# A change to a kernel

A Trainium2 kernel in raw Bass. Each change is traced through the code before it is run; then its result is given, and at the end why.

## The inputs

The reference program's inputs, by name, type and shape:

~~~text
x: float32 [6250, 256]
src: int32 [100000]
dst: int32 [100000]
L0_gnn_Wq: float32 [256, 256]
L0_gnn_bq: float32 [256]
L0_gnn_Wk: float32 [256, 256]
L0_gnn_bk: float32 [256]
L0_gnn_Wv: float32 [256, 256]
L0_gnn_bv: float32 [256]
L0_gnn_Wo: float32 [256, 256]
L0_gnn_bo: float32 [256]
L0_gnn_W1: float32 [256, 512]
L0_gnn_b1: float32 [512]
L0_gnn_W2: float32 [512, 256]
L0_gnn_b2: float32 [256]
L0_gnn_bn1_g: float32 [256]
L0_gnn_bn1_b: float32 [256]
L0_gnn_bn2_g: float32 [256]
L0_gnn_bn2_b: float32 [256]
L1_gnn_w1: float32 [256, 512]
L1_gnn_b1: float32 [512]
L1_gnn_eps1: float32 []
L1_gnn_w2: float32 [512, 512]
L1_gnn_b2: float32 [512]
L1_gnn_eps2: float32 []
L1_gnn_w3: float32 [512, 256]
L1_gnn_b3: float32 [256]
L1_gnn_eps3: float32 []
~~~

## The kernel

This version passes the check below. Parts that the changes do not touch are left out, as marked.

~~~python
import concourse.bass as bass
from concourse import mybir
from contextlib import ExitStack
# ... lines 4 to 9 stand in the diff
ACT = mybir.ActivationFunctionType
AX = mybir.AxisListType
N = 6250
E = 100000
D = 256
HEADS = 8
DH = D // HEADS
DFF = 512
HID = 512
P = 128
NB = 125
BLOCKS = N // NB
PAIRS = BLOCKS // 2
# ... lines 23 to 25 left out
T = 17
RE = T * P
TW = D + HEADS
EPP = 800
EP = E // EPP
REC = 4
# ... lines 32 to 36 left out
GD = 5
GB = NB // GD
CODES = BLOCKS * GD
CAP = 128
ROW = 16
ROWS = CAP // ROW
# ... lines 43 to 45 left out
CHUNKS_G = 5
# ... lines 47 to 54 stand in the diff
        held = engine.alloc_register(f"wait_value{next(WAIT_REGISTERS)}")
# ... lines 56 to 61 left out
        self.engine, self.sem, self.n = engine, sem, 0
    def step(self, instruction):
        self.n += 1
        instruction.then_inc(self.sem, 1)
        self.engine.wait_ge(self.sem, self.n)
    def restart(self):
        if self.n:
            self.engine.sem_clear(self.sem)
        self.n = 0
def build(nc, x, src, dst, Wq, bq, Wk, bk, Wv, bv, Wo, bo, W1, b1, W2, b2, g1, be1, g2, be2,
# ... lines 72 to 74 left out
    table1 = nc.dram_tensor("table1", (N, D), F32).ap()
    table2 = nc.dram_tensor("table2", (N, HID), F32).ap()
    table3 = nc.dram_tensor("table3", (N, D), F32).ap()
    x1 = nc.dram_tensor("x1", (N, D), F32).ap()
    pairs = nc.dram_tensor("pair_records", (E // ROW + ROWS, 2 * ROW), F32).ap()
    group_info = nc.dram_tensor("group_info", (BLOCKS, GB, 2), F32).ap()
    adjacency = nc.dram_tensor("adjacency", (DENSE, P, BLOCKS * NB), BF16).ap()
    spare = nc.dram_tensor("spare", (16, P), F32).ap()
    spare_rows = iter(range(16))
    with ExitStack() as ctx:
# ... lines 85 to 93 stand in the diff
        identity = sb("identity", [P, P])
        identity_bf = sb("identity_bf", [P, P], BF16)
        column = sb("column", [P, NB])
# ... lines 97 to 99 left out
        eps_ln = sb("eps_ln", [P, 1])
        eps_bn = sb("eps_bn", [P, 1])
        first_edge = sb("first_edge", [1, BLOCKS + 1], I32)
# ... lines 103 to 118 stand in the diff
        bnT = sb("bnT", [P, 4, 2])
        c1T = sb("c1T", [P, 4])
        one_eps = sb("one_eps", [P, 3])
# ... lines 122 to 127 stand in the diff
        wo_sb = early_sb("wo_sb", [P, 2, D])
        wf1_sb = early_sb("wf1_sb", [P, 2, DFF])
        wf2_sb = early_sb("wf2_sb", [P, 4, D])
        def phase_semaphores(phase):
# ... lines 132 to 135 left out
            def sem(name):
                taken.append(nc.alloc_semaphore(name))
                return taken[-1]
            phase.callback(clear)
            return sem
        def first_store(engine, stored):
            n = next(spare_rows)
            engine.dma_start(spare[n:n + 1, :], identity[0:1, :]).then_inc(stored, 16)
        def block_rows(table, b):
# ... lines 145 to 152 stand in the diff
            dst_loaded = sem("dst_loaded")
# ... lines 154 to 169 left out
            pair_stored = sem("pair_stored")
# ... lines 171 to 190 stand in the diff
            block_bf = early_tile("block_bf", [EP, EPP], BF16)
            local_bf = early_tile("local_bf", [EP, EPP], BF16)
            src_f = early_tile("src_f", [EP, EPP])
# ... lines 194 to 208 left out
            def _(sp):
# ... lines 210 to 212 left out
                with nc.allow_non_contiguous_dma("one neighbour per partition"):
                    sp.dma_start(dst_int[1:EP, 0:1], dst_rows[0:EP - 1, EPP - 1:EPP]).then_inc(dst_loaded, 16)
                    sp.dma_start(dst_int[0:EP - 1, EPP + 1:EPP + 2], dst_rows[1:EP, 0:1]).then_inc(dst_loaded, 16)
                sp.dma_start(src_int, src.rearrange("(p e) -> p e", e=EPP)).then_inc(src_loaded, 16)
                for n, w in enumerate((Wq, Wk, Wv)):
# ... lines 218 to 228 stand in the diff
                sp.dma_start(edges[E:E + RE, :].rearrange("(p e) c -> p (e c)", e=T),
                             tail.bitcast(I32).rearrange("p e c -> p (e c)")).then_inc(records_stored, 16)
                sp.wait_ge(pair_made, 1)
                sp.dma_start(pairs[0:E // ROW, :].rearrange("(p r) c -> p (r c)", p=EP),
                             pair_all.rearrange("p e c -> p (e c)")).then_inc(pair_stored, 16)
# ... lines 234 to 366 left out
        with ExitStack() as phase:
# ... lines 368 to 371 left out
            pair_ready, pair_summed, summed_read = sem("d_pair_ready"), sem("d_pair_summed"), sem("d_summed_read")
            stage_stored = [sem(f"d_stage_stored{k}") for k in range(2)]
# ... lines 374 to 386 stand in the diff
            block = phase.enter_context(nc.Block())
# ... lines 388 to 407 left out
            def _(dve):
                order = InOrder(dve, dve_order)
                dve.wait_ge(made, 2)
                for c in range(CHUNKS_G):
# ... lines 412 to 415 left out
                    dve.tensor_scalar(flat[:, 1, :], fetched[0:CHUNK, c, :, 1], group_sb[:, c, 1:2], None, ALU.subtract).then_inc(lists_ready, 1)
# ... lines 417 to 426 stand in the diff
                def copy_lists(c):
                    act.wait_ge(lists_turned, c + 1)
                    act.activation(lists[:, c, :, :].rearrange("p k g -> p (k g)"), banks[7][:, 0:2 * CHUNK], ACT.Copy).then_inc(lists_copied, 1)
# ... lines 430 to 441 left out
            def _(pe):
                for c in range(CHUNKS_G):
# ... lines 444 to 449 left out
                    for d in range(c * PER_CHUNK, (c + 1) * PER_CHUNK):
                        for h, (g0, g1) in enumerate(HALVES):
# ... lines 452 to 454 left out
# ... lines 455 to 462 stand in the diff
                return [sem(f"{name}{s}") for s in range(2)]
            def tiles(name, shape):
                return [phase.enter_context(nc.sbuf_tensor(f"{name}{s}", shape, F32)) for s in range(2)]
# ... lines 466 to 470 left out
            x_sb, norm, row = tiles("x_sb", [NB, D]), tiles("norm", [NB, D]), tiles("row", [NB, TW])
# ... lines 472 to 557 left out
        with ExitStack() as phase:
            sem = phase_semaphores(phase)
            def pair(name):
                return [sem(f"a_{name}{s}") for s in range(2)]
            def tiles(name, shape, dt=F32):
                return [phase.enter_context(nc.sbuf_tensor(f"a_{name}{s}", shape, dt)) for s in range(2)]
# ... lines 564 to 575 left out
# ... lines 576 to 582 stand in the diff
            biasT, scanned = tiles("biasT", [HEADS, P]), tiles("scanned", [HEADS, P + 1])
            ends, ends_parts = tiles("ends", [P, T, HEADS]), tiles("ends_parts", [P, 3, T, HEADS + 1], BF16)
            run_max, run_m, node_m = tiles("run_max", [NB, HEADS]), tiles("run_m", [NB, HEADS]), tiles("node_m", [NB, HEADS])
# ... lines 586 to 1033 left out
        with ExitStack() as phase:
            sem = phase_semaphores(phase)
            def pair(name):
                return [sem(f"f_{name}{s}") for s in range(2)]
# ... lines 1038 to 1094 left out
            def _(pe):
# ... lines 1096 to 1111 left out
                with pe.Fori(0, UNIT_PAIRS) as i:
                    up(1, i)
                    down(0, i)
# ... lines 1115 to 1121 stand in the diff
                return [sem(f"g_{name}{s}") for s in range(2)]
            def tiles(name, shape):
                return [phase.enter_context(nc.sbuf_tensor(f"g_{name}{s}", shape, F32)) for s in range(2)]
            variance_ready, spread_ready = sem("g_variance"), sem("g_spread")
            x_loaded, x_used, normed, turned = pair("x_loaded"), pair("x_used"), pair("normed"), pair("turned")
            var_ready, std_ready = pair("var_ready"), pair("std_ready")
# ... lines 1128 to 1135 stand in the diff
            @block.sync
# ... lines 1137 to 1188 left out
            def _(act):
# ... lines 1190 to 1193 left out
                def deviation(s, i):
                    act.wait_ge(var_ready[s], i + 1)
# ... lines 1196 to 1202 stand in the diff
                    rectify(0, i)
                    deviation(0, i + 1)
                    rectify(1, i)
                deviation(1, PAIRS - 1)
                rectify(0, PAIRS - 1)
                rectify(1, PAIRS - 1)
            @block.gpsimd
# ... lines 1210 to 1224 stand in the diff
                    for s in range(2):
                        pe.wait_ge(normed[s], i + 1)
# ... lines 1227 to 1232 stand in the diff
            k_tiles = D // P
            with ExitStack() as phase:
                sem = phase_semaphores(phase)
                def pair(name):
                    return [sem(f"l{n}_{name}{s}") for s in range(2)]
                def tiles(name, shape, dt=F32, count=2):
                    return [phase.enter_context(nc.sbuf_tensor(f"l{n}_{name}{s}", shape, dt)) for s in range(count)]
                QUARTERS = [(0, 4), (4, 8), (8, 12), (12, T)]
# ... lines 1241 to 1249 stand in the diff
                product, hidden_product, hidden_ready = pair("product"), pair("hidden_product"), pair("hidden_ready")
                result_ready, stored = pair("result_ready"), pair("stored")
                dve_order = sem(f"dve_order{6 + n}")
                few_loaded, few_gathered, few_ready, few_used = (pair("few_loaded"), pair("few_gathered"), pair("few_ready"),
# ... lines 1254 to 1280 stand in the diff
                    for b in range(BLOCKS, BLOCKS + 3):
                        step(b)
                block = phase.enter_context(nc.Block())
# ... lines 1284 to 1298 left out
                    return engine.snap(reg, min_val=0, max_val=E)
# ... lines 1300 to 1305 stand in the diff
                            sp.wait_ge(few_used[k.t], few_of(sp, few[k.t]) + 1)
                            sp.dma_start(few_record[k.t][:, :], edges[bass.ds(at, OV), :]).then_inc(few_loaded[k.t], 16)
                            sp.reg_add(few[k.t], few[k.t], 1)
                    def load_records(k):
# ... lines 1310 to 1313 left out
                        with sp.Fori(lo, hi, RE) as at:
                            sp.wait_ge(round_gathered[k.t], count_of(sp, rounds[k.t]) + 1)
                            sp.dma_start(record[k.t][:, :, :].rearrange("p j c -> p (j c)"),
                                         edges[bass.ds(at, RE), :].rearrange("(p j) c -> p (j c)", j=T)).then_inc(record_loaded[k.t], 16)
                            sp.reg_add(rounds[k.t], rounds[k.t], 1)
# ... lines 1319 to 1331 stand in the diff
                    def gather_few(k):
                        lo, hi = edge_range(pool, k)
                        with pool.Fori(lo, hi, OV) as at:
# ... lines 1335 to 1359 left out
                def _(dve):
                    order = InOrder(dve, dve_order)
# ... lines 1362 to 1369 stand in the diff
# ... lines 1370 to 1378 left out
                    def onehots(k):
# ... lines 1380 to 1383 left out
                        with dve.Fori(lo, hi, RE) as at:
                            before = count_of(dve, rounds[k.t])
                            dve.wait_ge(record_loaded[k.t], before * 16 + 16)
# ... lines 1387 to 1395 stand in the diff
                        s = k.s
# ... lines 1397 to 1404 stand in the diff
                            dve.wait_ge(x1_loaded[s], (k.i + 1) * 16)
                            dve.wait_ge(stored[s], (k.i + 1) * 16)
                            order.step(dve.tensor_tensor(result[s][:, :], z[s][:, :], x1_sb[s][:, :], ALU.add))
                            dve.sem_inc(result_ready[s], 1)
                            dve.sem_inc(x1_used[s], 1)
# ... lines 1410 to 1430 stand in the diff
                                       ACT.Copy).then_inc(zT_ready[k.s], 1)
                    def rectify(k):
# ... lines 1433 to 1436 left out
                    def store(k):
                        s = k.s
                        if not last_layer:
                            act.wait_ge(product[s], k.i + 1)
                            act.wait_ge(stored[s], (k.i + 1) * 16)
# ... lines 1442 to 1451 stand in the diff
                def _(pe):
                    rounds, few = counters(pe, "pe_r"), counters(pe, "pe_f")
                    for s in range(2):
                        pe.sem_inc(quarters_used[s], NQ)
                        pe.sem_inc(round_gathered[s], 1)
# ... lines 1457 to 1475 stand in the diff
                                pe.wait_ge(few_gathered[k.t], before * 16 + 16)
                                pe.matmul(total, few_onehot[k.t][:, :], few_rows[k.t][:, :], start=False, stop=False,
                                          skip_group_check=True).then_inc(few_used[k.t], 1)
# ... lines 1479 to 1507 left out
                    def down(k):
                        pe.wait_ge(hidden_ready[k.s], k.i * 4 + 4)
                        pe.wait_ge(result_ready[k.s], k.i + 1)
                        for c in range(4):
                            last = pe.matmul(product_ps[k.s][0:NB, 0:width], hiddenT[k.s][:, c, :], w2_sb[:, c, :],
# ... lines 1513 to 1521 stand in the diff
                sem = phase_semaphores(phase)
                def pair(name):
                    return [sem(f"l{n}_{name}{s}") for s in range(2)]
                def tiles(name, shape):
                    return [phase.enter_context(nc.sbuf_tensor(f"l{n}_{name}{s}", shape, F32)) for s in range(2)]
# ... lines 1527 to 1532 left out
                own_loaded, own_used, sum_turned, zT_ready = pair("own_loaded"), pair("own_used"), pair("sum_turned"), pair("zT_ready")
                product, result_ready, stored = pair("product"), pair("result_ready"), pair("stored")
# ... lines 1535 to 1540 stand in the diff
                def over_steps(engine, stages):
                    def step(b, j=0):
                        for stage, lag in stages:
                            if 0 <= b - lag < BLOCKS:
                                stage((b - lag) % 2, j + (b - lag) // 2)
                    for b in range(4):
                        step(b)
                    with engine.Fori(0, PAIRS - 2) as j:
                        step(4, j)
                        step(5, j)
                    for b in range(BLOCKS, BLOCKS + 3):
                        step(b)
# ... lines 1553 to 1564 left out
# ... lines 1565 to 1570 stand in the diff
                            with sp.Fori(lo, hi, RE) as at:
                                sp.wait_ge(round_gathered[s], count_of(sp, rounds[s]) + 1)
                                sp.dma_start(record[s][:, :, :].rearrange("p j c -> p (j c)"),
                                             edges[bass.ds(at, RE), :].rearrange("(p j) c -> p (j c)", j=T)).then_inc(record_loaded[s], 16)
# ... lines 1575 to 1595 left out
# ... lines 1596 to 1601 stand in the diff
                    def rounds_of(s, b):
                        lo, hi = edge_range(dve, b)
                        with dve.Fori(lo, hi, RE) as at:
                            before = count_of(dve, rounds[s])
                            dve.wait_ge(record_loaded[s], before * 16 + 16)
# ... lines 1607 to 1615 stand in the diff
                        dve.wait_ge(sums_ready[s], i + 1)
                        dve.wait_ge(own_loaded[s], (i + 1) * 16)
# ... lines 1618 to 1633 left out
                    finish(1, PAIRS - 1)
                @block.scalar
# ... lines 1636 to 1656 stand in the diff
                        pe.sem_inc(sum_turned[s], 1)
                    def rounds_of(s, i):
                        rows = gathered[s].rearrange("p (j c) -> p j c", c=w)
# ... lines 1660 to 1694 left out
def kernel(**inputs):
# ... lines 1696 to 1700 left out
    for name in _INS:
# ... lines 1702 to 1705 left out
        args.append(nc.dram_tensor(f"in_{name}", a.shape, mybir.dt.from_np(a.dtype), kind="ExternalInput").ap())
    args.append(nc.dram_tensor("out_0", (N, D), F32, kind="ExternalOutput").ap())
# ... lines 1708 to 1710 left out
~~~

## The check

Each version is built for the chip and then run in the instruction-level simulator with its race detector on. The run must end, and the outputs must be finite and agree with the reference within bounds. A version can fail by a data race, a semaphore race, a deadlock, NaN or inf, wrong values, a read of memory that it has not written, or a refusal by the build. The simulator fills memory that was never written with NaN and refuses most reads of bytes that still belong to an earlier tile.

## Change 1, to the kernel above

~~~diff
--- before.py
+++ after.py
@@ -4,6 +4,7 @@
 import itertools
 from collections import namedtuple
 F32 = mybir.dt.float32
+F32R = mybir.dt.float32r
 BF16 = mybir.dt.bfloat16
 I32 = mybir.dt.int32
 ALU = mybir.AluOpType
@@ -47,8 +48,11 @@
 PER_CHUNK = CHUNK // GB
 DENSE = BLOCKS // 2
 HIST = 200
-PARTS = [(0, 13), (13, 26), (26, 38), (38, 50)]
-PART = 13
+PARTS = [(0, 9), (9, 18), (18, 26), (26, 34), (34, 42), (42, 50)]
+PART = 9
+RING = 3
+PIECE = 4
+HIGH = -4096
 WAIT_REGISTERS = itertools.count()
 def wait_apart(engine, sem, value, least):
     if not isinstance(value, int):
@@ -85,9 +89,8 @@
         def sb(name, shape, dt=F32):
             return ctx.enter_context(nc.sbuf_tensor(name, shape, dt))
         banks = [ctx.enter_context(nc.psum_tensor(f"bank{n}", [P, 512], F32)) for n in range(8)]
-        arena = sb("arena", [P, 2 * N + BLOCKS * D])
-        hT = arena[:, 0:2 * N].rearrange("p (k n) -> p k n", k=2)
-        rows_sb = arena[0:NB, 2 * N:2 * N + BLOCKS * D].rearrange("p (b c) -> p b c", c=D)
+        arena = sb("arena", [P, 2 * N])
+        hT = arena[:, :].rearrange("p (k n) -> p k n", k=2)
         onehot = [sb(f"onehot{s}", [P, T, NB]) for s in range(2)]
         record = [sb(f"record{s}", [P, T, REC], I32) for s in range(2)]
         relative = [sb(f"relative{s}", [P, T]) for s in range(2)]
@@ -103,16 +106,10 @@
         dense_ends = sb("dense_ends", [1, 2, BLOCKS], I32)
         group_sb = sb("group_sb", [CHUNK, CHUNKS_G, 2])
         group_rows = sb("group_rows", [P, CHUNKS_G, ROWS], I32)
-        stats = sb("stats", [P, 2, BLOCKS, 6])
         moments = sb("moments", [P, 2, 2])
         gain = sb("gain", [P, 2])
         shift = sb("shift", [P, 2])
         spread = sb("spread", [P, 2])
-        w1_sb = sb("w1_sb", [P, 2, HID])
-        w2_sb = sb("w2_sb", [P, 4, HID])
-        w3_sb = sb("w3_sb", [P, 4, D])
-        c2_sb = sb("c2_sb", [NB, HID])
-        c3_sb = sb("c3_sb", [NB, D])
         boT = sb("boT", [P, 2])
         b1T = sb("b1T", [P, 4])
         b2T = sb("b2T", [P, 2])
@@ -122,6 +119,7 @@
         early = ctx.enter_context(ExitStack())
         def early_sb(name, shape, dt=F32):
             return early.enter_context(nc.sbuf_tensor(name, shape, dt))
+        stats = early_sb("stats", [P, 2, BLOCKS, 6])
         scores = early_sb("scores", [NB, BLOCKS, HEADS])
         wqkv_sb = early_sb("wqkv_sb", [P, 2, 3 * D])
         bqkv_sb = early_sb("bqkv_sb", [NB, 3 * D])
@@ -145,8 +143,6 @@
             return table[bass.ds(b * NB, NB), :]
         def node_columns(k, b):
             return hT[:, k, bass.ds(b * NB, NB)]
-        def rows_of(b):
-            return rows_sb[:, bass.ds(b, 1), :].rearrange("p o c -> p (o c)")
         with ExitStack() as phase:
             sem = phase_semaphores(phase)
             loaded = sem("weights_loaded")
@@ -171,20 +167,24 @@
             info_made = sem("info_made")
             info_stored = sem("info_stored")
             info_loaded = sem("info_loaded")
+            first, second = arena[:, :], phase.enter_context(nc.sbuf_tensor("scratch", [P, 11600], F32))[:, :]
+            def part_of(at, n):
+                return first[:, at:at + n] if at + n <= 2 * N else second[:, at - 2 * N:at - 2 * N + n]
             def piece(at, n):
-                return arena[0:EP, at:at + n]
-            classes = [piece(k * (BLOCKS + GB) * HIST // 2, (BLOCKS + GB) * HIST // 2).bitcast(BF16).rearrange("p (c e) -> p c e", e=HIST)
+                return part_of(at, n)[0:EP, :]
+            AT = [0, 15000]
+            classes = [piece(AT[k], (BLOCKS + GB) * HIST // 2).bitcast(BF16).rearrange("p (c e) -> p c e", e=HIST)
                        for k in range(2)]
-            dst_int = piece(15000, EPP + 2).bitcast(I32)
-            dst_f = piece(15802, EPP + 2)
-            record_all = piece(16604, EPP * REC).rearrange("p (e c) -> p e c", c=REC)
-            compared = piece(19804, EPP)
-            src_int = piece(20604, EPP).bitcast(I32)
-            pair_all = piece(21404, 2 * EPP).rearrange("p (e c) -> p e c", c=2)
-            whole = piece(23004, EPP).bitcast(I32)
-            tail = arena[:, 23804:23804 + T * REC].rearrange("p (e c) -> p e c", c=REC)
-            eps_f = arena[:, 23872:23875]
-            pair_tail = arena[0:ROWS, 23876:23876 + 2 * ROW]
+            dst_int = piece(7500, EPP + 2).bitcast(I32)
+            dst_f = piece(8302, EPP + 2)
+            record_all = piece(9104, EPP * REC).rearrange("p (e c) -> p e c", c=REC)
+            compared = piece(22500, EPP)
+            src_int = piece(23300, EPP).bitcast(I32)
+            pair_all = piece(12500 + 0, 2 * EPP).rearrange("p (e c) -> p e c", c=2)
+            whole = piece(14100, EPP).bitcast(I32)
+            tail = part_of(12304, T * REC).rearrange("p (e c) -> p e c", c=REC)
+            eps_f = part_of(12372, 3)
+            pair_tail = part_of(12376, 2 * ROW)[0:ROWS, :]
             def early_tile(name, shape, dt=F32):
                 return phase.enter_context(nc.sbuf_tensor(name, shape, dt))
             group_f = early_tile("group_f", [EP, EPP])
@@ -218,11 +218,9 @@
                     sp.dma_start(wqkv_sb[:, :, n * D:(n + 1) * D], w.rearrange("(k p) n -> p k n", p=P)).then_inc(loaded, 16)
                 for n, b in enumerate((bq, bk, bv)):
                     sp.dma_start(bqkv_sb[:, n * D:(n + 1) * D], b.partition_broadcast(NB)).then_inc(loaded, 16)
-                for tile, w in ((wo_sb, Wo), (wf1_sb, W1), (wf2_sb, W2), (w1_sb, w1), (w2_sb, w2), (w3_sb, w3)):
+                for tile, w in ((wo_sb, Wo), (wf1_sb, W1), (wf2_sb, W2)):
                     sp.dma_start(tile[:, :, :], w.rearrange("(k p) n -> p k n", p=P)).then_inc(loaded, 16)
-                sp.dma_start(c2_sb[:, :], c2.partition_broadcast(NB)).then_inc(loaded, 16)
-                sp.dma_start(c3_sb[:, :], c3.partition_broadcast(NB)).then_inc(loaded, 16)
-                n_loads = 14
+                n_loads = 9
                 sp.wait_ge(records_made, 1)
                 sp.dma_start(edges[0:E, :].rearrange("(p e) c -> p (e c)", e=EPP),
                              record_all.bitcast(I32).rearrange("p e c -> p (e c)")).then_inc(records_stored, 16)
@@ -374,13 +372,13 @@
             dve_order = sem("d_dve_order")
             def tile(name, shape, dt=F32):
                 return phase.enter_context(nc.sbuf_tensor(f"d_{name}", shape, dt))
-            RING = 8
+            HOT = 8
             fetched = tile("fetched", [P, CHUNKS_G, CAP, 2])
             flat = tile("flat", [CHUNK, 2, CAP])
             lists = tile("lists", [P, CHUNKS_G, 2, CHUNK])
             low_iota, code_iota = tile("low_iota", [P, P], BF16), tile("code_iota", [P, CODES], BF16)
-            low_hot = [tile(f"low_hot{k}", [P, P], BF16) for k in range(RING)]
-            code_hot = [tile(f"code_hot{k}", [P, CODES], BF16) for k in range(RING)]
+            low_hot = [tile(f"low_hot{k}", [P, P], BF16) for k in range(HOT)]
+            code_hot = [tile(f"code_hot{k}", [P, CODES], BF16) for k in range(HOT)]
             stage = [tile(f"stage{k}", [P, BLOCKS, NB], BF16) for k in range(2)]
             HALVES = [(g, min(g + 2, GB)) for g in range(0, GB, 2)]
             NH = len(HALVES)
@@ -417,10 +415,10 @@
                     dve.wait_ge(lists_copied, c + 1)
                     for k in range(CHUNK):
                         g = c * CHUNK + k
-                        if g >= RING:
-                            dve.wait_ge(pair_summed, g + 1 - RING)
-                        dve.tensor_scalar(low_hot[g % RING][:, :], low_iota[:, :], lists[:, c, 0, k:k + 1], None, ALU.is_equal)
-                        dve.tensor_scalar(code_hot[g % RING][:, :], code_iota[:, :], lists[:, c, 1, k:k + 1], None,
+                        if g >= HOT:
+                            dve.wait_ge(pair_summed, g + 1 - HOT)
+                        dve.tensor_scalar(low_hot[g % HOT][:, :], low_iota[:, :], lists[:, c, 0, k:k + 1], None, ALU.is_equal)
+                        dve.tensor_scalar(code_hot[g % HOT][:, :], code_iota[:, :], lists[:, c, 1, k:k + 1], None,
                                           ALU.is_equal).then_inc(pair_ready, 1)
             @block.scalar
             def _(act):
@@ -455,8 +453,8 @@
                             for g in range(g0, g1):
                                 at = d * GB + g
                                 pe.wait_ge(pair_ready, at + 1)
-                                pe.matmul(banks[n % 7][:, (g - g0) * CODES:(g - g0 + 1) * CODES], low_hot[at % RING][:, :],
-                                          code_hot[at % RING][:, :], start=True, stop=True).then_inc(pair_summed, 1)
+                                pe.matmul(banks[n % 7][:, (g - g0) * CODES:(g - g0 + 1) * CODES], low_hot[at % HOT][:, :],
+                                          code_hot[at % HOT][:, :], start=True, stop=True).then_inc(pair_summed, 1)
         with ExitStack() as phase:
             sem = phase_semaphores(phase)
             def pair(name):
@@ -576,7 +574,7 @@
             block_done = pair("block_done")
             tables_ready = sem("tables_ready")
             dve_order = sem("dve_order3")
-            gathered0 = [arena[:, 2 * N + s * T * TW:2 * N + (s + 1) * T * TW] for s in range(2)]
+            gathered0 = [t[:, :] for t in tiles("gathered", [P, T * TW])]
             onehot_bf, onehotT = tiles("onehot_bf", [P, T, NB], BF16), tiles("onehotT", [NB, T, P], BF16)
             last_flag, reset, data = tiles("last_flag", [P, T]), tiles("reset", [P, HEADS, T]), tiles("data", [P, HEADS, T])
             local, bias = tiles("local", [P, HEADS, T]), tiles("bias", [P, HEADS])
@@ -1115,7 +1113,6 @@
                     up(0, i + 1)
                     down(1, i)
                 down(0, UNIT_PAIRS)
-        early.close()
         with ExitStack() as phase:
             sem = phase_semaphores(phase)
             def pair(name):
@@ -1128,8 +1125,8 @@
             x1_ready, x1_stored, centred, h_ready, h_stored = (pair("x1_ready"), pair("x1_stored"), pair("centred"),
                                                                pair("h_ready"), pair("h_stored"))
             dve_order = sem("dve_order5")
-            x_sb, yT, x1_sb, norm = (tiles("x_sb", [NB, D]), tiles("yT", [P, 2, NB]), tiles("x1_sb", [NB, D]),
-                                     tiles("norm", [NB, D]))
+            x_sb, yT, x1_sb, norm, h_sb = (tiles("x_sb", [NB, D]), tiles("yT", [P, 2, NB]), tiles("x1_sb", [NB, D]),
+                                           tiles("norm", [NB, D]), tiles("h_sb", [NB, D]))
             six, two, std = tiles("six", [NB, 6]), tiles("two", [NB, 2]), tiles("std", [NB, 1])
             y_ps = banks[0:2]
             block = phase.enter_context(nc.Block())
@@ -1196,7 +1193,8 @@
                     act.activation(std[s][:, :], two[s][:, 1:2], ACT.Sqrt, bias=eps_ln[0:NB, :]).then_inc(std_ready[s], 1)
                 def rectify(s, i):
                     act.wait_ge(centred[s], i + 1)
-                    act.activation(rows_of(2 * i + s), norm[s][:, :], ACT.Relu).then_inc(h_ready[s], 1)
+                    act.wait_ge(h_stored[s], (i + 1) * 16)
+                    act.activation(h_sb[s][:, :], norm[s][:, :], ACT.Relu).then_inc(h_ready[s], 1)
                 deviation(0, 0)
                 with act.Fori(0, PAIRS - 1) as i:
                     deviation(1, i)
@@ -1210,15 +1208,16 @@
             def _(pool):
                 for s in range(2):
                     first_store(pool, x1_stored[s])
+                    first_store(pool, h_stored[s])
                 with pool.Fori(0, PAIRS) as i:
                     for s in range(2):
                         wait_apart(pool, x1_ready[s], i + 1, 1)
                         pool.dma_start(block_rows(x1, 2 * i + s), x1_sb[s][:, :]).then_inc(x1_stored[s], 16)
                         wait_apart(pool, h_ready[s], i + 2, 1)
-                        pool.dma_start(block_rows(table1, 2 * i + s), rows_of(2 * i + s)).then_inc(h_stored[s], 16)
+                        pool.dma_start(block_rows(table1, 2 * i + s), h_sb[s][:, :]).then_inc(h_stored[s], 16)
                 for s in range(2):
                     pool.wait_ge(x1_stored[s], 16 * (PAIRS + 1))
-                    pool.wait_ge(h_stored[s], 16 * PAIRS)
+                    pool.wait_ge(h_stored[s], 16 * (PAIRS + 1))
             @block.tensor
             def _(pe):
                 with pe.Fori(0, PAIRS) as i:
@@ -1227,6 +1226,7 @@
                         for m in range(2):
                             last = pe.transpose(y_ps[s][0:NB, m * P:(m + 1) * P], yT[s][:, m, :], identity[:, :])
                         last.then_inc(turned[s], 1)
+        early.close()
         Place = namedtuple("Place", "b s i dense t u")
         def mixed_layer(n, table):
             last_layer = n == 2
@@ -1241,9 +1241,12 @@
                 NQ = len(QUARTERS)
                 record_loaded, round_gathered, quarters_used = pair("record_loaded"), pair("round_gathered"), pair("quarters_used")
                 rows_gathered = [[sem(f"l{n}_rows_gathered{t}_{q}") for q in range(NQ)] for t in range(2)]
-                part_loaded = [sem(f"l{n}_part_loaded{c}") for c in range(len(PARTS))]
-                part_cast = [sem(f"l{n}_part_cast{c}") for c in range(len(PARTS))]
-                part_used = [sem(f"l{n}_part_used{c}") for c in range(len(PARTS))]
+                part_loaded = [sem(f"l{n}_part_loaded{r}") for r in range(RING)]
+                part_cast = [sem(f"l{n}_part_cast{r}") for r in range(RING)]
+                part_used = [sem(f"l{n}_part_used{r}") for r in range(RING)]
+                rows_loaded = [sem(f"l{n}_rows_loaded{r}") for r in range(2)]
+                rows_cut, rows_higher, rows_lower = sem(f"l{n}_rows_cut"), sem(f"l{n}_rows_higher"), sem(f"l{n}_rows_lower")
+                own_loaded, own_used = pair("own_loaded"), pair("own_used")
                 onehot_ready, sums_ready, sums_read, z_ready = (pair("onehot_ready"), pair("sums_ready"), pair("sums_read"),
                                                                 pair("z_ready"))
                 x1_loaded, x1_used, sum_turned, zT_ready = pair("x1_loaded"), pair("x1_used"), pair("sum_turned"), pair("zT_ready")
@@ -1254,27 +1257,39 @@
                                                                  pair("few_used"))
                 few_record, few_relative = tiles("few_record", [OV, REC], I32), tiles("few_relative", [OV, 1])
                 few_onehot, few_rows = tiles("few_onehot", [OV, NB]), tiles("few_rows", [OV, D])
-                z = tiles("z", [NB, D])
-                zT = tiles("zT", [P, k_tiles, NB]) if not last_layer else None
+                width = HID if n == 0 else D
+                def piece(rows, at, n):
+                    return arena[0:rows, 2 * T * D + at:2 * T * D + at + n]
+                z = [piece(NB, s * D, D) for s in range(2)]
+                result = [piece(NB, 2 * D + s * HID, width) for s in range(2)]
+                zT = [piece(P, 1536 + s * 250, 2 * NB).rearrange("p (k n) -> p k n", n=NB) for s in range(2)]
+                hiddenT = [piece(P, 2036 + s * 500, 4 * NB).rearrange("p (k n) -> p k n", n=NB) for s in range(2)]
                 x1_sb = tiles("x1_sb", [NB, D]) if last_layer else None
-                hiddenT = tiles("hiddenT", [P, 4, NB]) if n == 0 else None
-                width = HID if n == 0 else D
-                result = tiles("result", [NB, width])
-                packed = tiles("packed", [P, PART, NB], BF16, len(PARTS))
-                part = tiles("part", [P, PART, NB], F32, len(PARTS))
+                weights_loaded = sem(f"l{n}_weights_loaded")
+                w1_sb, w2_sb = ((tiles("w1_sb", [P, 2, HID], F32, 1)[0], tiles("w2_sb", [P, 4, HID], F32, 1)[0]) if n == 0 else (None, None))
+                c3_sb = tiles("c3_sb", [NB, D], F32, 1)[0] if last_layer else None
+                own = tiles("own", [NB, D])
+                packed = tiles("packed", [P, PART, NB], BF16, RING)
+                part = tiles("part", [P, PART, NB], F32R, RING)
+                rows_sb = phase.enter_context(nc.sbuf_tensor(f"l{n}_rows", [NB, BLOCKS, 2 * D], F32R))
+                PIECES = [(h, min(h + PIECE, BLOCKS)) for h in range(0, BLOCKS, PIECE)]
+                taken = [arena[0:NB, 2 * T * D + r * PIECE * D:2 * T * D + (r + 1) * PIECE * D].rearrange("p (h c) -> p h c", c=D) for r in range(2)]
+                cut = arena[0:NB, 2 * T * D + 2 * PIECE * D:2 * T * D + 3 * PIECE * D].rearrange("p (h c) -> p h c", c=D)
                 gathered = [arena[:, t * T * D:(t + 1) * T * D].rearrange("p (j c) -> p j c", c=D) for t in range(2)]
                 sum_ps, turn_ps, product_ps, hidden_ps = banks[0:2], banks[2:4], banks[4:6], banks[6:8]
                 target = table2 if n == 0 else out
                 def place(b, j):
                     u = b // 2
                     return Place(j * 4 + b, b % 2, j * 2 + u, b % 2 == 1, u % 2, j * 2 + u)
-                def over_steps(engine, stages):
+                def over_steps(engine, stages, after_first=None):
                     def step(b, j=0):
                         for stage, lag in stages:
                             if 0 <= b - lag < BLOCKS:
                                 stage(place(b - lag, j))
                     for b in range(6):
                         step(b)
+                        if b == 0 and after_first is not None:
+                            after_first()
                     with engine.Fori(0, PAIRS // 2 - 1) as j:
                         for b in range(6, 10):
                             step(b, j)
@@ -1300,6 +1315,12 @@
                 @block.sync
                 def _(sp):
                     rounds, few = counters(sp, "sp_r"), counters(sp, "sp_f")
+                    def load_weights():
+                        if last_layer:
+                            sp.dma_start(c3_sb[:, :], c3.partition_broadcast(NB)).then_inc(weights_loaded, 16)
+                        else:
+                            for tile, w in ((w1_sb, w1), (w2_sb, w2)):
+                                sp.dma_start(tile[:, :, :], w.rearrange("(k p) n -> p k n", p=P)).then_inc(weights_loaded, 16)
                     def load_few(k):
                         lo, hi = edge_range(sp, k)
                         with sp.Fori(lo, hi, OV) as at:
@@ -1319,13 +1340,25 @@
                     def load_parts(k):
                         if k.dense:
                             for c, (h0, h1) in enumerate(PARTS):
-                                sp.wait_ge(part_cast[c], k.u + 1)
-                                sp.dma_start(packed[c][:, 0:h1 - h0, :].rearrange("p h n -> p (h n)"),
-                                             adjacency[bass.ds(k.u, 1), :, h0 * NB:h1 * NB].rearrange("o p x -> (o p) x")).then_inc(part_loaded[c], 16)
-                    def load_x1(k):
-                        sp.wait_ge(x1_used[k.s], k.i + 1)
-                        sp.dma_start(x1_sb[k.s][:, :], block_rows(x1, k.b)).then_inc(x1_loaded[k.s], 16)
-                    over_steps(sp, [(load_records, 0), (load_parts, -1)] + ([(load_x1, 0)] if last_layer else []))
+                                r = c % RING
+                                sp.wait_ge(part_cast[r], k.u * 2 + c // RING + 1)
+                                sp.dma_start(packed[r][:, 0:h1 - h0, :].rearrange("p h n -> p (h n)"),
+                                             adjacency[bass.ds(k.u, 1), :, h0 * NB:h1 * NB].rearrange("o p x -> (o p) x")).then_inc(part_loaded[r], 16)
+                    def load_own(k):
+                        sp.wait_ge(own_used[k.s], k.i + 1)
+                        sp.dma_start(own[k.s][:, :], block_rows(table, k.b)).then_inc(own_loaded[k.s], 16)
+                        if last_layer:
+                            sp.wait_ge(x1_used[k.s], k.i + 1)
+                            sp.dma_start(x1_sb[k.s][:, :], block_rows(x1, k.b)).then_inc(x1_loaded[k.s], 16)
+                    def load_rows():
+                        load_weights()
+                        for m, (h0, h1) in enumerate(PIECES):
+                            if m >= 2:
+                                sp.wait_ge(rows_lower, m - 1)
+                            for p0, p1 in ((0, 112), (112, NB)):
+                                sp.dma_start(taken[m % 2][p0:p1, 0:h1 - h0, :],
+                                             table[h0 * NB:h1 * NB, :].rearrange("(h p) c -> p h c", p=NB)[p0:p1, :, :]).then_inc(rows_loaded[m % 2], 16)
+                    over_steps(sp, [(load_records, 0), (load_own, 1), (load_parts, 1)], load_rows)
                 @block.gpsimd
                 def _(pool):
                     rounds, few = counters(pool, "pool_r"), counters(pool, "pool_f")
@@ -1362,8 +1395,23 @@
                     rounds, few = counters(dve, "dve_r"), counters(dve, "dve_f")
                     for s in range(2):
                         dve.sem_inc(sums_read[s], 1)
+                        dve.sem_inc(own_used[s], 1)
                         if last_layer:
                             dve.sem_inc(x1_used[s], 1)
+                    def split_rows():
+                        for m, (h0, h1) in enumerate(PIECES):
+                            dve.wait_ge(rows_loaded[m % 2], (m // 2 + 1) * 32)
+                            if m:
+                                dve.wait_ge(rows_higher, m)
+                            order.step(dve.tensor_scalar(cut[:, 0:h1 - h0, :].bitcast(I32), taken[m % 2][:, 0:h1 - h0, :].bitcast(I32),
+                                                         HIGH, None, ALU.bitwise_and))
+                            dve.sem_inc(rows_cut, 1)
+                            dve.tensor_tensor(rows_sb[:, h0:h1, D:2 * D], taken[m % 2][:, 0:h1 - h0, :], cut[:, 0:h1 - h0, :],
+                                              ALU.subtract).then_inc(rows_lower, 1)
+                        dve.wait_ge(rows_lower, len(PIECES))
+                        order.restart()
+                        if last_layer:
+                            dve.wait_ge(weights_loaded, 16)
                     def onehot_few(k):
                         lo, hi = edge_range(dve, k)
                         with dve.Fori(lo, hi, OV) as at:
@@ -1387,9 +1435,9 @@
                             order.step(dve.tensor_scalar(relative[k.t][:, :], record[k.t][:, :, 1].bitcast(F32),
                                                          minus_base[:, bass.ds(k.b, 1)], None, ALU.add))
                             dve.wait_ge(quarters_used[k.t], before * NQ + NQ)
-                            dve.tensor_tensor(onehot[k.t][:, :, :], column[:, :].unsqueeze(1).broadcast_to([P, T, NB]),
-                                              relative[k.t][:, :].unsqueeze(2).broadcast_to([P, T, NB]),
-                                              ALU.is_equal).then_inc(onehot_ready[k.t], 1)
+                            for j in range(T):
+                                last = dve.tensor_scalar(onehot[k.t][:, j, :], column[:, :], relative[k.t][:, j:j + 1], None, ALU.is_equal)
+                            last.then_inc(onehot_ready[k.t], 1)
                             dve.reg_add(rounds[k.t], rounds[k.t], 1)
                             order.restart()
                     def finish(k):
@@ -1397,8 +1445,12 @@
                         dve.wait_ge(sums_ready[s], k.i + 1)
                         if not last_layer:
                             dve.wait_ge(sum_turned[s], k.i + 1)
-                        order.step(dve.scalar_tensor_tensor(z[s][:, :], rows_of(k.b), one_eps[0:NB, n:n + 1],
+                        dve.wait_ge(own_loaded[s], (k.i + 1) * 16)
+                        order.step(dve.scalar_tensor_tensor(z[s][:, :], own[s][:, :], one_eps[0:NB, n:n + 1],
                                                             sum_ps[s][0:NB, 0:D], ALU.mult, ALU.add))
+                        dve.sem_inc(own_used[s], 1)
+                        if k.dense:
+                            order.step(dve.tensor_tensor(z[s][:, :], z[s][:, :], sum_ps[s][0:NB, D:2 * D], ALU.add))
                         dve.sem_inc(sums_read[s], 1)
                         if last_layer:
                             order.step(dve.tensor_tensor(z[s][:, :], z[s][:, :], c3_sb[:, :], ALU.add))
@@ -1410,21 +1462,30 @@
                         else:
                             dve.sem_inc(z_ready[s], 1)
                         order.restart()
-                    over_steps(dve, [(onehots, 0), (finish, 1)])
+                    over_steps(dve, [(onehots, 0), (finish, 1)], split_rows)
                 @block.scalar
                 def _(act):
                     for s in range(2):
                         act.sem_inc(result_ready[s], 1)
                         first_store(act, stored[s])
-                    for c in range(len(PARTS)):
-                        act.sem_inc(part_cast[c], 1)
-                    def cast_parts(k):
+                    for r in range(RING):
+                        act.sem_inc(part_cast[r], 1)
+                    def mark_rows():
+                        for m, (h0, h1) in enumerate(PIECES):
+                            act.wait_ge(rows_cut, m + 1)
+                            act.activation(rows_sb[:, h0:h1, 0:D], cut[:, 0:h1 - h0, :], ACT.Copy).then_inc(rows_higher, 1)
+                    def cast_parts(k, use):
                         if k.dense:
-                            for c, (h0, h1) in enumerate(PARTS):
-                                act.wait_ge(part_loaded[c], (k.u + 1) * 16)
-                                act.wait_ge(part_used[c], k.u + 1)
-                                act.activation(part[c][:, 0:h1 - h0, :].rearrange("p h n -> p (h n)"),
-                                               packed[c][:, 0:h1 - h0, :].rearrange("p h n -> p (h n)"), ACT.Copy).then_inc(part_cast[c], 1)
+                            for r in range(RING):
+                                h0, h1 = PARTS[use * RING + r]
+                                act.wait_ge(part_loaded[r], (k.u * 2 + use + 1) * 16)
+                                act.wait_ge(part_used[r], k.u * 2 + use + 1)
+                                act.activation(part[r][:, 0:h1 - h0, :].rearrange("p h n -> p (h n)"),
+                                               packed[r][:, 0:h1 - h0, :].rearrange("p h n -> p (h n)"), ACT.Copy).then_inc(part_cast[r], 1)
+                    def cast_first(k):
+                        cast_parts(k, 0)
+                    def cast_second(k):
+                        cast_parts(k, 1)
                     def copy_turned(k):
                         act.wait_ge(sum_turned[k.s], k.i + 2)
                         act.activation(zT[k.s][:, :, :].rearrange("p k n -> p (k n)"), turn_ps[k.s][:, 0:k_tiles * NB],
@@ -1442,10 +1503,11 @@
                             act.activation(result[s][:, :], product_ps[s][0:NB, 0:width], ACT.Copy).then_inc(result_ready[s], 1)
                         act.wait_ge(result_ready[s], k.i + 2)
                         act.dma_start(block_rows(target, k.b), result[s][:, :]).then_inc(stored[s], 16)
+                    mark_rows()
                     if n == 0:
-                        over_steps(act, [(cast_parts, -1), (copy_turned, 1), (rectify, 2), (store, 3)])
+                        over_steps(act, [(cast_second, 0), (cast_first, -1), (copy_turned, 1), (rectify, 2), (store, 3)])
                     else:
-                        over_steps(act, [(cast_parts, -1), (store, 1)])
+                        over_steps(act, [(cast_second, 0), (cast_first, -1), (store, 1)])
                     for s in range(2):
                         act.wait_ge(stored[s], 16 * (PAIRS + 1))
                 @block.tensor
@@ -1457,19 +1519,25 @@
                         pe.sem_inc(few_used[s], 1)
                         if not last_layer:
                             pe.sem_inc(sum_turned[s], 1)
-                    for c in range(len(PARTS)):
-                        pe.sem_inc(part_used[c], 1)
+                    for r in range(RING):
+                        pe.sem_inc(part_used[r], 1)
+                    def inputs_here():
+                        if not last_layer:
+                            pe.wait_ge(weights_loaded, 32)
+                        pe.wait_ge(rows_higher, len(PIECES))
+                        pe.wait_ge(rows_lower, len(PIECES))
                     def sums(k):
                         total = sum_ps[k.s][0:NB, 0:D]
                         lo, hi = edge_range(pe, k)
                         pe.wait_ge(sums_read[k.s], k.i + 1)
                         if k.dense:
                             for c, (h0, h1) in enumerate(PARTS):
-                                pe.wait_ge(part_cast[c], k.u + 2)
+                                r = c % RING
+                                pe.wait_ge(part_cast[r], k.u * 2 + c // RING + 2)
                                 for h in range(h0, h1):
-                                    last = pe.matmul(total, part[c][0:NB, h - h0, :], rows_sb[:, h, :], start=(h == 0), stop=False,
-                                                     skip_group_check=True)
-                                last.then_inc(part_used[c], 1)
+                                    last = pe.matmul(sum_ps[k.s][0:NB, :], part[r][0:NB, h - h0, :], rows_sb[:, h, :],
+                                                     start=(h == 0), stop=False, skip_group_check=True)
+                                last.then_inc(part_used[r], 1)
                             with pe.Fori(lo, hi, OV) as at:
                                 before = few_of(pe, few[k.t])
                                 pe.wait_ge(few_ready[k.t], before + 1)
@@ -1513,9 +1581,9 @@
                                              start=(c == 0), stop=(c == 3))
                         last.then_inc(product[k.s], 1)
                     if n == 0:
-                        over_steps(pe, [(sums, 0), (turn, 1), (up, 2), (down, 3)])
+                        over_steps(pe, [(sums, 0), (turn, 1), (up, 2), (down, 3)], inputs_here)
                     else:
-                        over_steps(pe, [(sums, 0)])
+                        over_steps(pe, [(sums, 0)], inputs_here)
         def wide_layer(n, table, w):
             k_tiles = w // P
             with ExitStack() as phase:
@@ -1535,6 +1603,10 @@
                 dve_order = sem(f"dve_order{6 + n}")
                 own, z = tiles("own", [NB, w]), tiles("z", [NB, w])
                 zT = tiles("zT", [P, k_tiles, NB])
+                result = tiles("result", [NB, D])
+                weights_loaded = sem(f"l{n}_weights_loaded")
+                w3_sb = phase.enter_context(nc.sbuf_tensor(f"l{n}_w3_sb", [P, 4, D], F32))
+                c2_sb = phase.enter_context(nc.sbuf_tensor(f"l{n}_c2_sb", [NB, HID], F32))
                 wide = phase.enter_context(nc.sbuf_tensor(f"l{n}_wide", [P, T * w], F32))
                 gathered = [arena[:, 0:T * w], wide[:, :]]
                 sum_ps, turn_ps, product_ps = banks[0:2], banks[2:4], banks[4:6]
@@ -1565,6 +1637,8 @@
                 @block.sync
                 def _(sp):
                     rounds = counters(sp, "sp_r")
+                    sp.dma_start(w3_sb[:, :, :], w3.rearrange("(k p) n -> p k n", p=P)).then_inc(weights_loaded, 16)
+                    sp.dma_start(c2_sb[:, :], c2.partition_broadcast(NB)).then_inc(weights_loaded, 16)
                     with sp.Fori(0, PAIRS) as i:
                         for s in range(2):
                             lo, hi = edge_range(sp, 2 * i + s)
@@ -1596,6 +1670,7 @@
                 def _(dve):
                     order = InOrder(dve, dve_order)
                     rounds = counters(dve, "dve_r")
+                    dve.wait_ge(weights_loaded, 32)
                     for s in range(2):
                         dve.sem_inc(own_used[s], 1)
                         dve.sem_inc(sums_read[s], 1)
@@ -1607,9 +1682,9 @@
                             order.step(dve.tensor_scalar(relative[s][:, :], record[s][:, :, 1].bitcast(F32),
                                                          minus_base[:, bass.ds(b, 1)], None, ALU.add))
                             dve.wait_ge(quarters_used[s], before * NQ + NQ)
-                            dve.tensor_tensor(onehot[s][:, :, :], column[:, :].unsqueeze(1).broadcast_to([P, T, NB]),
-                                              relative[s][:, :].unsqueeze(2).broadcast_to([P, T, NB]),
-                                              ALU.is_equal).then_inc(onehot_ready[s], 1)
+                            for j in range(T):
+                                last = dve.tensor_scalar(onehot[s][:, j, :], column[:, :], relative[s][:, j:j + 1], None, ALU.is_equal)
+                            last.then_inc(onehot_ready[s], 1)
                             dve.reg_add(rounds[s], rounds[s], 1)
                             order.restart()
                     def finish(s, i):
@@ -1636,21 +1711,24 @@
                 def _(act):
                     for s in range(2):
                         act.sem_inc(result_ready[s], 1)
+                        first_store(act, stored[s])
                     def copy_turned(s, i):
                         act.wait_ge(sum_turned[s], i + 2)
                         act.activation(zT[s][:, :, :].rearrange("p k n -> p (k n)"), turn_ps[s][:, 0:k_tiles * NB],
                                        ACT.Relu).then_inc(zT_ready[s], 1)
                     def store(s, i):
                         act.wait_ge(product[s], i + 1)
-                        act.activation(rows_of(2 * i + s), product_ps[s][0:NB, 0:D], ACT.Copy).then_inc(result_ready[s], 1)
+                        act.wait_ge(stored[s], (i + 1) * 16)
+                        act.activation(result[s][:, :], product_ps[s][0:NB, 0:D], ACT.Copy).then_inc(result_ready[s], 1)
                         act.wait_ge(result_ready[s], i + 2)
-                        act.dma_start(block_rows(table3, 2 * i + s), rows_of(2 * i + s)).then_inc(stored[s], 16)
+                        act.dma_start(block_rows(table3, 2 * i + s), result[s][:, :]).then_inc(stored[s], 16)
                     over_steps(act, [(copy_turned, 1), (store, 2)])
                     for s in range(2):
-                        act.wait_ge(stored[s], 16 * PAIRS)
+                        act.wait_ge(stored[s], 16 * (PAIRS + 1))
                 @block.tensor
                 def _(pe):
                     rounds = counters(pe, "pe_r")
+                    pe.wait_ge(weights_loaded, 32)
                     for s in range(2):
                         pe.sem_inc(quarters_used[s], NQ)
                         pe.sem_inc(round_gathered[s], 1)
~~~

### Trace

1. Inventory, in diff order.
 - Constants: F32R; six PARTS of at most 9; RING 3, PIECE 4, HIGH -4096.
 - Arena shrinks to 2N = 12500 columns; rows_sb and rows_of leave it.
 - stats moves to the early stack; w1, w2, w3, c2, c3 move into layer phases, and n_loads goes 14 to 9.
 - Setup scratch is split over arena and a new [P, 11600] tile.
 - Dense-build ring is renamed HOT (8).
 - gathered0 becomes own tiles.
 - early.close() moves after the g phase, which gains h_sb and initial h_stored stores.
 - mixed_layer: ring semaphores, own tiles, arena aliases, load_rows/split_rows/mark_rows, F32R matmuls of 512 columns, after_first hook, 17 tensor_scalar per one-hot.
 - wide_layer: result tiles, first stores, local weights.

2. Setup scratch. `classes` take (50+25)*200/2 = 7500 columns each: 0..7500 and 15000..22500. dst_int 7500..8302, dst_f ..9104, record_all ..12304, tail ..12372, eps_f ..12375, pair_tail 12376..12408: all at most 12500, so in `first`. pair_all 12500..14100, whole 14100..14900, compared 22500..23300, src_int 23300..24100 are in `second`, ending at exactly 11600. No pair overlaps and none straddles. The removed weight DMAs number five; 14-5 = 9.

3. HOT renames every printed ring use with the old value 8. The global RING = 3 does not reach that phase through the changed lines.

4. g phase. Does `act.wait_ge(h_stored[s], (i + 1) * 16)` get its first 16? `first_store(pool, h_stored[s])` supplies it. For i=1, 32 needs store 0, issued after its h_ready; rectify i=1 then overwrites safely. The final wait 16*(PAIRS+1) counts 26 DMAs. stats and other early tiles stay alive until after this phase, so the later close only frees them.

5. first_store draws from `spare_rows = iter(range(16))`. Printed users now are g 4, two mixed layers 2 each, wide 2: ten. Any use in earlier phases is on left-out lines; six remain. The printed lines show no exhaustion.

6. Arena aliases in mixed_layer. gathered ends at 8704. Offsets beyond it: taken 0..1024 and 1024..2048, cut 2048..3072; z 0..512, result 512..1536, zT 1536..2036, hiddenT 2036..3036. The end is 11776 of 12500. May z overwrite taken early? DVE waits `rows_lower` 13 before any finish. zT on ACT follows sum_turned from PE, which waited on both rows_higher and rows_lower. hiddenT overlaps cut; ACT's own reads of cut precede it and DVE's are covered by rows_lower. result follows the same chain. Closed.

7. Row splitting. Thirteen pieces (48..50 last). SP issues pieces 0 and 1 freely; m=2 waits rows_lower >= 1, freeing taken[0]; m=12 waits 11, freeing piece 10's buffer. Each piece posts 32, and only one per rows_loaded semaphore is in flight, so 32*(m//2+1) means both of its DMAs landed. DVE at m>0 waits rows_higher >= m before rewriting cut; its own subtract reads cut earlier in its FIFO. The AND completes through order.step before rows_cut and before the subtract. ACT waits rows_cut m+1. PE waits 13 and 13. The column ranges 0:D and D:2D are disjoint.

8. Legality of `tensor_scalar` bitwise_and on I32 views: in the Trainium skill's vector scalar-operand page, bit-vector mode passes raw bits and the immediate is a raw 32-bit pattern, so -4096 clears 12 low bits. cut + lower equals the row exactly. fp32r multiplies: part holds small counts, high has few mantissa bits, lower has at most twelve. The Trainium skill does not say fp32r's width; the design gives it reduced-mantissa pieces, and both matmul operands are F32R tiles written as F32R.

9. Dense PSUM. Output [125, 512] fp32 is exactly one 2 KiB bank. b%2 chooses both bank and density, so bank 1 is always dense; start at h=0 covers all columns. few matmuls add to 0:D. finish adds D:2D after an ordered first write of z, with one PSUM input per instruction, then raises sums_read.

10. Parts ring, u=0: load c=0..2 needs part_cast 1 (seeded); c=3..5 needs 2, after cast_first. cast_first waits loaded 16 and used 1; cast_second 32 and used 2. PE waits cast 2 for c<3 and 3 after. u=1: load waits 3 and 4, cast 48 and 64, PE 4 and 5. u=24: cast_second waits loaded 800 and used 50; used reaches 51 only at the end. Counts agree, and a repeat DMA on a semaphore waits for the earlier cast.

11. Can the new lags deadlock? SP: step 0 load_records(0), all rows; step 1 own(0); step 2 own(1), parts(1). ACT: mark_rows, cast_first(1), then cast_second(1) at step 1. DVE onehots(0) needs only records and PE step 0, so split_rows starts. PE sums(1) releases used 2 for cast_second(1); turn(0) comes after sums(1), and ACT's copy_turned(0) after cast_second(1).
 Middle trip, ACT step 2: cast_first(3) needs SP step 4, which needs own_used[1] = 2 from finish(1); that needs sums(1), already fed. PE's up(0) and turn(1) need no later ACT step. The same holds at even b: cast_first(b+1) rests on finish(b-1), which rests on cast_second(b-1).
 End: steps 6..49 in 11 trips of 4; SP loads parts(49) at step 50. No cycle, where each block takes only one round of loads.

12. own: DVE seeds own_used 1; DMA i waits i+1; finish waits own_loaded 16(i+1) and increments after the ordered read. x1 follows the same pattern. Weights: PE waits 32 before step 1 (up starts at step 2); DVE waits 16 for c3 before its first finish.

13. One-hots: 17 tensor_scalar with an fp32 [P,1] scalar, relative ordered by order.step; the last increments. The Trainium skill gives VectorE's queue as strict FIFO. All 17 write distinct j.

14. Wide layer: result reuse waits stored, seeded by first_store; final count 26*16. PE and DVE both wait weights 32.

15. SBUF in mixed n=0, bytes per partition: arena 50000, onehot 17000, rows_sb 102400, part 13500, packed 6750, w1+w2 12288, own 2048, few_* about 3100, record, relative, identities and column about 1950: about 209000. Printed small tiles add roughly 1200, giving about 210200 against about 212,800 usable (about 208 KiB). Left-out small tiles prevent an exact total; the printed ones fit, narrowly.

16. Weighing. No certain fault appears. The riskiest new access is the reuse of taken/cut by z, zT and hiddenT, closed by `dve.wait_ge(rows_lower, len(PIECES))` and PE's two waits. Residual risks are space and a builder rule on F32R operands. A pass is forecast.

Verdict before the run: it passes the check (chance of passing: 71 in 100).

### Result

The version failed with a data race.

~~~text
RaceCondition: Single-core race (core 0)
WRITE(arena) without proper synchronization with prior op READ(arena) which is DVE instruction #4750, but this WRITE is only synchronized with DVE instructions through #4749.
Prior Instruction I-14835 : DVE TensorTensor out=[dt.float32r@l0_rows_set+256:[[25600, 125], [512, 4], [1, 256]]] in=[dt.float32@arena_set+8704:[[12500, 125], [1, 1024]], dt.float32@arena_set+10752:[[12500, 125], [1, 1024]]] op=AluOpType.subtract  update:S[l0_rows_lower]++1
Current Instruction I-14838 : DVE TensorScalarPtr wait:S[l0_rows_higher]>=1 out=[dt.int32@arena_set+10752:[[12500, 125], [1, 1024]]] in=[dt.int32@arena_set+9728:[[12500, 125], [1, 1024]], -4096] op0=AluOpType.bitwise_and reverse0=False op1=AluOpType.bypass reverse1=False apply_transpose=False is_tensor_scalar_addr=False is_scalar_tensor_tensor=False is_tensor_tensor_scan=False negate_second_output=False  update:S[dve_order6]++1
~~~

## Trying a fix

The prior instruction is piece 0's subtract in `split_rows`: it reads `taken[0]` at 8704 and `cut` at 8704 + 2*4*256 = 10752. The current one is piece 1's bitwise AND: it reads `taken[1]` at 9728 and writes `cut` at 10752. Its only wait, `rows_higher` at 1, proves that ACT's copy finished. The last `order.step` proves piece 0's AND, number #4749, but not the subtract #4750. Step 7 wrongly took FIFO order as completion. The added `split_rows` loop set this off. A repair can have DVE wait for `rows_lower` to reach m before each later AND. That semaphore already counts the subtracts, so no new count is needed. The other printed reuses of these areas wait for 13 subtracts or, for `taken`, for m - 1.

~~~diff
--- before.py
+++ after.py
@@ -1404,4 +1404,5 @@
                             if m:
                                 dve.wait_ge(rows_higher, m)
+                                dve.wait_ge(rows_lower, m)
                             order.step(dve.tensor_scalar(cut[:, 0:h1 - h0, :].bitcast(I32), taken[m % 2][:, 0:h1 - h0, :].bitcast(I32),
                                                          HIGH, None, ALU.bitwise_and))
~~~

At piece m exactly m subtracts have been issued, so the wait is met by earlier work, cannot deadlock, and orders every DVE read of `cut` before its rewrite. All counts and the space stay as they were. The run stopped in the first mixed layer, so the parts ring, the 512-column F32R matmuls and the later layers remain unproven. SP now loads parts after the next block's records, which rests on left-out waits. A pass is somewhat likelier than not. Chance of passing: 68 in 100.

The patched version passed the check.

The run confirms the cure: subtract and next AND are now really ordered, and the later layers passed too. What it gives up is any overlap of those two; the change stands whole, and the patched version was not run on a chip. "Its only wait" is true of the printed instruction alone: DVE also waits on `rows_loaded[m % 2]`, which at m=1 proves no subtract.

## Why change 1 failed

The rule comes from the message: a write must be synchronized with the earlier read of the same bytes, even when both run on DVE. Before the change no row was split, so there was no shared `cut` tile to rewrite. For m >= 2, SP's `rows_lower >= m - 1` reaches DVE through the load, but proves subtracts only through piece m-2.

On a chip the harm is unclear. The Trainium skill's vector engine page describes a drain between DVE ops but says an op that is not held starts earlier. Its measured stale cases are read-after-write, not this write-after-read. Not run.

The trace in hindsight. Step 7 went wrong where it closed DVE's own reuse with "its own subtract reads cut earlier in its FIFO". The new code shows the need elsewhere: the AND goes through `order.step` before the subtract on the same engine, and `dve.wait_ge(rows_lower, len(PIECES))` stands after the loop on DVE itself. No such wait stood between a subtract and the next AND.

A list of DVE's waits in trip m=1 would have shown it: `rows_loaded[1]` at 32 and `rows_higher` at 1, with piece 1 loaded by SP without any `rows_lower` wait. Step 16 was right that the waits it named close the reuse of `taken` and `cut` by `z`, `zT` and `hiddenT`, but it carried the error forward by calling that the riskiest access: those waits cover what follows the split, not the reuse of `cut` between pieces. For ACT's reads of `cut` before `hiddenT`, step 6 names only that they come earlier on ACT, which is the same thin ground. Its conclusion holds, because `copy_turned` makes ACT wait for PE's turn, and PE waits for `rows_higher` at 13 before that turn. Step 15's narrow fit was not the failure.

To carry over. When a loop reuses one scratch tile, check every reader's completion before the next trip's write, including a reader on the writing engine itself. Here the other engine's semaphore and queue order did not stand in for the subtract's own `rows_lower`.
